# A change to a kernel

A Trainium2 kernel in Tile. Each change is traced through the code before it is run; then its result is given, and at the end why.

## The inputs

From the reference program:

~~~python
kernel_name = 'mk_decoder_postln_d2_seqx_r4_847a3f'
~~~

The reference program's inputs, by name, type and shape:

~~~text
x: float32 [16, 128, 512]
ctx_512: float32 [16, 128, 128]
L0_attn_wq: float32 [512, 512]
L0_attn_bq: float32 [512]
L0_attn_wk: float32 [128, 512]
L0_attn_bk: float32 [128]
L0_attn_wv: float32 [128, 512]
L0_attn_bv: float32 [128]
L0_attn_wo: float32 [512, 512]
L0_attn_bo: float32 [512]
L0_xattn_Wq: float32 [2048, 512]
L0_xattn_w_kc_q: float32 [16, 128, 384]
L0_xattn_w_kc_kv: float32 [16, 128, 128]
L0_xattn_W_qr: float32 [16, 384, 64]
L0_xattn_W_kr: float32 [16, 128, 64]
L0_xattn_Wo: float32 [512, 2048]
L0_ffn_w1: float32 [1408, 512]
L0_ffn_w2: float32 [1408, 512]
L0_ffn_w3: float32 [512, 1408]
L1_attn_Wqkv: float32 [512, 1536]
L1_attn_bqkv: float32 [1536]
L1_attn_Wout: float32 [512, 512]
L1_attn_bout: float32 [512]
L1_attn_slopes: float32 [16]
L1_xattn_Wq: float32 [512, 512]
L1_xattn_Wkv_expand: float32 [1024, 128]
L1_xattn_Wout: float32 [512, 512]
L1_ffn_gate_weight: float32 [8, 512]
L1_ffn_gate_up_weights: float32 [8, 704, 512]
L1_ffn_down_weights: float32 [8, 512, 352]
L1_ffn_shared_gate_up: float32 [1408, 512]
L1_ffn_shared_down: float32 [512, 704]
~~~

## The kernel

This version passes the check below.

~~~python
import math
from contextlib import ExitStack
import numpy as np
import concourse.bass as bass
import concourse.tile as tile
from concourse import mybir
from concourse._compat import with_exitstack
from concourse.masks import make_identity
F32 = mybir.dt.float32
AF = mybir.ActivationFunctionType
ALU = mybir.AluOpType
AX = mybir.AxisListType
P = 128
NB = 16
D = 512
KC = D // P
H = 16
HD = 32
KV = 4
DC = 128
R = 64
DCQ = 384
F0 = 1408
NF0 = F0 // P
E = 8
FE = 352
NX = E + 2
ECH = (128, 128, 96)
RAW = D + DCQ + 3 * R + DC + D
NEG = -1.0e30
EPS = 1e-5
@with_exitstack
def decoder_kernel(ctx: ExitStack, tc: tile.TileContext, a: dict, out: bass.AP):
    nc = tc.nc
    const = ctx.enter_context(tc.tile_pool(name="const", bufs=1))
    xp = ctx.enter_context(tc.tile_pool(name="x", bufs=1))
    small = ctx.enter_context(tc.tile_pool(name="small", bufs=6))
    pre = ctx.enter_context(tc.tile_pool(name="pre", bufs=2))
    psum = ctx.enter_context(tc.tile_pool(name="psum", bufs=1, space=bass.MemoryType.PSUM))
    banks = {"mm": 2, "sc": 3, "pt": 2, "av": 1}
    def bank(tag, shape, name):
        return psum.tile(shape, F32, tag=tag, name=name, bufs=banks[tag])
    ident = const.tile([P, P], F32, tag="ident", name="ident")
    make_identity(nc, ident)
    nhalf = const.tile([P, 1], F32, tag="nhalf", name="nhalf")
    nc.gpsimd.memset(nhalf, -0.5)
    ones = const.tile([P, P], F32, tag="ones", name="ones")
    nc.gpsimd.memset(ones, 1.0)
    def load_const(name, shape, src):
        t = const.tile(shape, F32, tag=name, name=name)
        nc.sync.dma_start(t, src)
        return t
    x = [xp.tile([P, D], F32, tag=f"x{b}", name=f"x{b}") for b in range(NB)]
    def load_x(b0, b1):
        for b in range(b0, b1):
            nc.sync.dma_start(x[b], a["x"][b])
    def bc(t, n):
        return t.unsqueeze(1).broadcast_to([t.shape[0], n, t.shape[1]])
    def spread(t, n):
        return t.unsqueeze(2).broadcast_to([t.shape[0], t.shape[1], n])
    def layernorm(b):
        st = small.tile([P, 6], F32, tag="st", name="st")
        nc.vector.bn_stats(st, x[b])
        mv = small.tile([P, 2], F32, tag="mv", name="mv")
        nc.vector.bn_aggr(mv, st)
        ve = small.tile([P, 1], F32, tag="ve", name="ve")
        nc.gpsimd.tensor_scalar(ve, mv[:, 1:2], EPS, None, ALU.add)
        rstd = small.tile([P, 1], F32, tag="rstd", name="rstd")
        nc.gpsimd.tensor_tensor(rstd, ve, nhalf, ALU.pow)
        nc.vector.tensor_scalar(x[b], x[b], mv[:, 0:1], rstd, ALU.subtract, ALU.mult)
    def transpose_x(xT, b, at):
        tr = bank("mm", [P, KC, P], "tr")
        for k in range(KC):
            nc.tensor.transpose(tr[:, k, :], x[b][:, k * P : (k + 1) * P], ident)
        nc.scalar.copy(xT[:, :, at : at + P], tr)
    def project_out(oT, wo, b):
        po = bank("mm", [P, D], "po")
        for c in range(KC):
            nc.tensor.matmul(po, lhsT=oT[:, c, :], rhs=wo[:, c, :], start=(c == 0), stop=(c == KC - 1))
        nc.vector.tensor_tensor(x[b], x[b], po, ALU.add)
        layernorm(b)
    class Pipeline:
        def __init__(self, lags):
            self.lags, self.items, self.n = lags, [], 0
        def step(self):
            for stage, lag in sorted(enumerate(self.lags), key=lambda s: s[1]):
                i = self.n - lag
                if 0 <= i < len(self.items):
                    self.items[i][stage]()
            self.n += 1
        def push(self, stages):
            self.items.append(stages)
            self.step()
        def drain(self):
            for _ in range(max(self.lags)):
                self.step()
    class Softmax:
        def __init__(self, pool, scores, mask):
            self.pool, self.scores, self.mask = pool, scores, mask
        def probabilities(self):
            sc = bank("sc", [P, 4, P], "sc")
            self.scores(sc)
            src = sc
            if self.mask is not None:
                src = self.pool.tile([P, 4, P], F32, tag="t", name="t", bufs=2)
                nc.vector.tensor_tensor(src, sc, bc(self.mask, 4), ALU.add)
            nmx = small.tile([P, 4], F32, tag="nmx", name="nmx")
            nc.vector.tensor_reduce(nmx, src, axis=AX.X, op=ALU.max, negate=True)
            sm = small.tile([P, 4], F32, tag="sm", name="sm")
            p = self.pool.tile([P, 4, P], F32, tag="p", name="p", bufs=3)
            for j in range(4):
                nc.scalar.activation(
                    p[:, j, :], src[:, j, :], AF.Exp, bias=nmx[:, j : j + 1], accum_out=sm[:, j : j + 1]
                )
            rs = small.tile([P, 4], F32, tag="rs", name="rs")
            nc.vector.reciprocal(rs, sm)
            nc.gpsimd.tensor_tensor(p, p, spread(rs, P), ALU.mult)
            self.p = p
        def transpose(self):
            pt = bank("pt", [P, 4, P], "pt")
            for j in range(4):
                nc.tensor.transpose(pt[:, j, :], self.p[:, j, :], ident)
            self.pT = self.pool.tile([P, 4, P], F32, tag="pT", name="pT", bufs=3)
            nc.vector.tensor_copy(self.pT, pt)
    GB = 4
    TG = GB * P
    NG = NB // GB
    raws = []
    def load_raw(i):
        t = pre.tile([P, 2, RAW], F32, tag="pre", name=f"raw{i}")
        nc.sync.dma_start(t, a["l0x_raw"][i].rearrange("p (h n) -> p h n", h=2))
        raws.append(t)
    with tc.tile_pool(name="p1", bufs=1) as p1:
        w = p1.tile([P, KC, 768], F32, tag="w", name="w")
        for k in range(KC):
            nc.sync.dma_start(w[:, k, :], a["l0a_wqkv"][:, k, :])
        load_x(0, 1)
        rc = p1.tile([P, 640], F32, tag="rc", name="rc")
        nc.sync.dma_start(rc, a["rope_c"].partition_broadcast(P))
        rsn = p1.tile([P, 640], F32, tag="rsn", name="rsn")
        nc.sync.dma_start(rsn, a["rope_s"].partition_broadcast(P))
        cols = p1.tile([P, 4, 5], F32, tag="cols", name="cols")
        nc.sync.dma_start(cols, a["l0a_cols"])
        load_x(1, GB)
        mask1 = load_const("mask1", [P, P], a["mask_add"])
        bv = p1.tile([P, P], F32, tag="bv", name="bv")
        nc.sync.dma_start(bv, a["l0a_bv"].partition_broadcast(P))
        bo = p1.tile([P, D], F32, tag="bo", name="bo")
        nc.sync.dma_start(bo, a["l0a_bo"].partition_broadcast(P))
        wo = p1.tile([P, KC, D], F32, tag="wo", name="wo")
        nc.sync.dma_start(wo, a["l0a_wo"])
        wr = p1.tile([P, KC, 640], F32, tag="wr", name="wr")
        halves = "p (h t d) -> p h t d"
        for k in range(KC):
            t1 = p1.tile([P, 640], F32, tag="t1", name="t1", bufs=2)
            wk4 = w[:, k, 0:640].rearrange(halves, t=2, d=16)
            s4 = rsn.rearrange(halves, t=2, d=16)
            t4 = t1.rearrange(halves, t=2, d=16)
            for t in range(2):
                nc.gpsimd.tensor_tensor(t4[:, :, t, :], wk4[:, :, 1 - t, :], s4[:, :, t, :], ALU.mult)
            nc.vector.tensor_tensor(wr[:, k, :], w[:, k, 0:640], rc, ALU.mult)
            nc.vector.tensor_tensor(wr[:, k, :], wr[:, k, :], t1, ALU.add)
        br = p1.tile([P, 5], F32, tag="br", name="br")
        b2 = p1.tile([P, 5], F32, tag="b2", name="b2")
        nc.vector.tensor_tensor(br, cols[:, 0, :], cols[:, 2, :], ALU.mult)
        nc.vector.tensor_tensor(b2, cols[:, 1, :], cols[:, 3, :], ALU.mult)
        nc.vector.tensor_tensor(br, br, b2, ALU.add)
        load_x(GB, NB)
        load_raw(0)
        load_raw(1)
        pipe = Pipeline((0, 2, 3))
        for g in range(NG):
            xT = p1.tile([P, KC, TG], F32, tag="xT", name="xT", bufs=2)
            for i in range(GB):
                transpose_x(xT, g * GB + i, i * P)
                nc.gpsimd.tensor_tensor(x[g * GB + i], x[g * GB + i], bo, ALU.add)
            qkT = p1.tile([P, 5, TG], F32, tag="qkT", name="qkT", bufs=2)
            for c in range(5):
                pq = bank("mm", [P, TG], "pq")
                for k in range(KC):
                    nc.tensor.matmul(
                        pq, lhsT=wr[:, k, c * P : (c + 1) * P], rhs=xT[:, k, :], start=(k == 0), stop=(k == KC - 1)
                    )
                nc.scalar.activation(qkT[:, c, :], pq, AF.Identity, bias=br[:, c : c + 1])
            pv = bank("mm", [P, GB, P], "pv")
            for i in range(GB):
                for k in range(KC):
                    nc.tensor.matmul(
                        pv[:, i, :], lhsT=xT[:, k, i * P : (i + 1) * P], rhs=w[:, k, 640:768],
                        start=(k == 0), stop=(k == KC - 1),
                    )
            v = p1.tile([P, GB, P], F32, tag="v", name="v", bufs=2)
            nc.vector.tensor_tensor(v, pv, bc(bv, GB), ALU.add)
            for i in range(GB):
                held = {}
                for c in range(KV):
                    rows = slice(c * HD, (c + 1) * HD)
                    toks = slice(i * P, (i + 1) * P)
                    def scores(sc, qkT=qkT, rows=rows, toks=toks):
                        for j in range(4):
                            nc.tensor.matmul(
                                sc[:, j, :], lhsT=qkT[rows, j, toks], rhs=qkT[rows, 4, toks], start=True, stop=True
                            )
                    s = Softmax(p1, scores, mask1)
                    def values(s=s, v=v, i=i, c=c, rows=rows, held=held, b=g * GB + i):
                        if c == 0:
                            held["av"] = bank("av", [P, KC, P], "av")
                        nc.tensor.matmul(held["av"][rows], lhsT=v[:, i, rows], rhs=s.pT, start=True, stop=True)
                        if c == KV - 1:
                            oT = p1.tile([P, KC, P], F32, tag="oT", name="oT", bufs=2)
                            nc.vector.tensor_copy(oT, held["av"])
                            project_out(oT, wo, b)
                    pipe.push((s.probabilities, s.transpose, values))
        pipe.drain()
    with tc.tile_pool(name="p2", bufs=1) as p2:
        GB2 = 2
        TG2 = GB2 * P
        wqr = p2.tile([P, KC, H * R], F32, tag="wqr", name="wqr")
        mT = [p2.tile([P, D], F32, tag=f"mT{h}", name=f"mT{h}") for h in range(H)]
        wkr = p2.tile([P, H * R], F32, tag="wkr", name="wkr")
        nc.sync.dma_start(wkr, a["l0x_wkr"])
        c2 = load_const("c2", [P, DC], a["rope2_c"])
        s2 = load_const("s2", [P, DC], a["rope2_s"])
        for i in range(H // 2):
            if i >= 2:
                load_raw(i)
            raw = raws[i]
            pc = bank("sc", [P, 2, R], "pc")
            for j in range(2):
                for q in range(3):
                    nc.tensor.matmul(
                        pc[:, j, :], lhsT=raw[:, j, D + q * P : D + (q + 1) * P],
                        rhs=raw[:, j, D + DCQ + q * R : D + DCQ + (q + 1) * R], start=(q == 0), stop=(q == 2),
                    )
            ch = p2.tile([P, 2, R], F32, tag="ch", name="ch", bufs=2)
            nc.vector.tensor_copy(ch, pc)
            for j in range(2):
                o = D + DCQ + 3 * R
                pm = bank("mm", [P, D], "pm")
                nc.tensor.matmul(pm, lhsT=raw[:, j, o : o + DC], rhs=raw[:, j, o + DC : o + DC + D], start=True, stop=True)
                nc.scalar.copy(mT[2 * i + j], pm)
            pg = bank("pt", [P, KC, 2, R], "pg")
            for k in range(KC):
                for j in range(2):
                    nc.tensor.matmul(
                        pg[:, k, j, :], lhsT=raw[:, j, k * P : (k + 1) * P], rhs=ch[:, j, :], start=True, stop=True
                    )
            nc.vector.tensor_copy(
                wqr[:, :, i * P : (i + 1) * P], pg.rearrange("p k j r -> p k (j r)")
            )
        pipe = Pipeline((0, 2, 3))
        for g in range(NB // GB2):
            ct = p2.tile([P, GB2, DC], F32, tag="ct", name="ct", bufs=2)
            nc.sync.dma_start(ct, a["ctx"][g * GB2 : (g + 1) * GB2].rearrange("b l d -> l b d"))
            kvr = p2.tile([P, GB2, DC], F32, tag="kvr", name="kvr", bufs=2)
            t2 = p2.tile([P, GB2, DC], F32, tag="t2", name="t2")
            hd = DC // 2
            nc.gpsimd.tensor_tensor(t2[:, :, 0:hd], ct[:, :, hd:DC], bc(s2[:, 0:hd], GB2), ALU.mult)
            nc.gpsimd.tensor_tensor(t2[:, :, hd:DC], ct[:, :, 0:hd], bc(s2[:, hd:DC], GB2), ALU.mult)
            nc.gpsimd.tensor_tensor(kvr, ct, bc(c2, GB2), ALU.mult)
            nc.gpsimd.tensor_tensor(kvr, kvr, t2, ALU.add)
            pk = bank("mm", [P, GB2, P], "pk")
            for i in range(GB2):
                nc.tensor.transpose(pk[:, i, :], kvr[:, i, :], ident)
            kvT = p2.tile([P, TG2], F32, tag="kvT", name="kvT")
            nc.scalar.copy(kvT, pk.rearrange("p b l -> p (b l)"))
            xT = p2.tile([P, KC, TG2], F32, tag="xT", name="xT", bufs=2)
            for i in range(GB2):
                transpose_x(xT, g * GB2 + i, i * P)
            qT = p2.tile([P, 8, TG2], F32, tag="qT", name="qT")
            kT = p2.tile([P, 8, TG2], F32, tag="kT", name="kT")
            for c in range(0, 8, 2):
                pq = bank("mm", [P, 2, TG2], "pq")
                for j in range(2):
                    for k in range(KC):
                        nc.tensor.matmul(
                            pq[:, j, :], lhsT=wqr[:, k, (c + j) * P : (c + j + 1) * P], rhs=xT[:, k, :],
                            start=(k == 0), stop=(k == KC - 1),
                        )
                nc.scalar.copy(qT[:, c : c + 2, :], pq)
                pk2 = bank("mm", [P, 2, TG2], "pk2")
                for j in range(2):
                    nc.tensor.matmul(
                        pk2[:, j, :], lhsT=wkr[:, (c + j) * P : (c + j + 1) * P], rhs=kvT, start=True, stop=True
                    )
                nc.vector.tensor_copy(kT[:, c : c + 2, :], pk2)
            for i in range(GB2):
                held = {}
                toks = slice(i * P, (i + 1) * P)
                for n in range(4):
                    par, c0 = n % 2, (n // 2) * 4
                    rows = slice(par * R, (par + 1) * R)
                    def scores(sc, qT=qT, kT=kT, rows=rows, toks=toks, c0=c0):
                        for j in range(4):
                            nc.tensor.matmul(
                                sc[:, j, :], lhsT=qT[rows, c0 + j, toks], rhs=kT[rows, c0 + j, toks],
                                start=True, stop=True,
                            )
                    s = Softmax(p2, scores, None)
                    def values(s=s, kvr=kvr, i=i, n=n, held=held, b=g * GB2 + i):
                        av = bank("av", [P, 4, P], "av")
                        nc.tensor.matmul(av, lhsT=kvr[:, i, :], rhs=s.pT, start=True, stop=True)
                        cc = p2.tile([P, 4, P], F32, tag="cc", name="cc", bufs=5)
                        nc.scalar.copy(cc, av)
                        held[n] = cc
                        if n == 3:
                            po = bank("mm", [P, D], "po")
                            for h in range(H):
                                m = 2 * (h // 8) + h % 2
                                nc.tensor.matmul(
                                    po, lhsT=held[m][:, (h // 2) % 4, :], rhs=mT[h], start=(h == 0), stop=(h == H - 1)
                                )
                            nc.vector.tensor_tensor(x[b], x[b], po, ALU.add)
                            layernorm(b)
                    pipe.push((s.probabilities, s.transpose, values))
        pipe.drain()
    p4w = tc.tile_pool(name="p4w", bufs=1)
    p4w_ = p4w.__enter__()
    with tc.tile_pool(name="p3", bufs=1) as p3:
        ws = []
        for n, (pool, tag) in enumerate(((pre, "pre"), (pre, "pre"), (p3, "w3"))):
            wt = pool.tile([P, F0 * KC], F32, tag=tag, name=f"ffn_w{n}")
            for q in range(4):
                cut = slice(q * F0, (q + 1) * F0)
                nc.sync.dma_start(wt[:, cut], a[f"l0f_w{n + 1}"][:, cut])
            part = p3.tile([P, 44], F32, tag="part", name="part", bufs=2)
            for q in range(4):
                nc.vector.tensor_reduce(
                    part[:, q * 11 : (q + 1) * 11],
                    wt[:, q * F0 : (q + 1) * F0].rearrange("p (m n) -> p m n", n=P),
                    axis=AX.X, op=ALU.add, apply_absolute_value=True,
                )
            one = small.tile([P, 1], F32, tag="one", name="one")
            nc.vector.tensor_reduce(one, part, axis=AX.X, op=ALU.add)
            ptot = bank("av", [P, 1], "ptot")
            nc.tensor.matmul(ptot, lhsT=ones, rhs=one, start=True, stop=True)
            th = small.tile([P, 1], F32, tag="th", name=f"th{n}")
            nth = small.tile([P, 1], F32, tag="nth", name=f"nth{n}")
            nc.vector.tensor_scalar(th, ptot, 1.0 / (D * F0), 1e-8, ALU.mult, ALU.add)
            nc.vector.tensor_scalar(nth, th, -0.5, None, ALU.mult)
            nc.vector.tensor_scalar(th, th, 0.5, None, ALU.mult)
            for q in range(4):
                cut = slice(q * F0, (q + 1) * F0)
                below = p3.tile([P, F0], F32, tag="below", name="below", bufs=2)
                nc.gpsimd.tensor_scalar(below, wt[:, cut], nth, -1.0, ALU.is_lt, ALU.mult)
                nc.vector.scalar_tensor_tensor(wt[:, cut], wt[:, cut], th, below, ALU.is_gt, ALU.add)
            ws.append(wt)
        w1, w2 = (t.rearrange("p (k f) -> p k f", k=KC) for t in ws[:2])
        w3 = ws[2].rearrange("p (f d) -> p f d", d=D)
        wq4 = p4w_.tile([P, KC, 3 * D], F32, tag="wq4", name="wq4")
        nc.sync.dma_start(wq4, a["l1a_wqkv"])
        wo4 = p4w_.tile([P, KC, D], F32, tag="wo4", name="wo4")
        nc.sync.dma_start(wo4, a["l1a_wo"])
        for g in range(NG):
            xT = p3.tile([P, KC, TG], F32, tag="xT", name="xT", bufs=2)
            for i in range(GB):
                transpose_x(xT, g * GB + i, i * P)
            hT = []
            for f in range(NF0):
                pa = bank("sc", [P, TG], "pa")
                pb = bank("pt", [P, TG], "pb")
                for dst, wt in ((pa, w1), (pb, w2)):
                    for k in range(KC):
                        nc.tensor.matmul(
                            dst, lhsT=wt[:, k, f * P : (f + 1) * P], rhs=xT[:, k, :],
                            start=(k == 0), stop=(k == KC - 1),
                        )
                sg = p3.tile([P, TG], F32, tag="sg", name="sg", bufs=2)
                nc.scalar.activation(sg, pa, AF.Sigmoid)
                ht = p3.tile([P, TG], F32, tag="hT", name="hT", bufs=NF0 + 3)
                nc.vector.tensor_tensor(ht, sg, pb, ALU.mult)
                hT.append(ht)
            for i in range(GB):
                b = g * GB + i
                po = bank("mm", [P, D], "po")
                for f in range(NF0):
                    nc.tensor.matmul(
                        po, lhsT=hT[f][:, i * P : (i + 1) * P], rhs=w3[:, f, :], start=(f == 0), stop=(f == NF0 - 1)
                    )
                nc.vector.tensor_tensor(x[b], x[b], po, ALU.add)
                layernorm(b)
    with tc.tile_pool(name="p4", bufs=1) as p4:
        diff = load_const("diff", [P, P], a["diff_t"])
        maskT = load_const("maskT", [P, P], a["mask_t"])
        nsl = p4.tile([P, H], F32, tag="nsl", name="nsl")
        nc.sync.dma_start(nsl, a["l1a_slopes"].partition_broadcast(P))
        nc.vector.tensor_scalar(nsl, nsl, -1.0, None, ALU.mult)
        bcol = p4.tile([P, 8], F32, tag="bcol", name="bcol")
        nc.sync.dma_start(bcol, a["l1a_bcol"])
        bv4 = p4.tile([P, D], F32, tag="bv4", name="bv4")
        nc.sync.dma_start(bv4, a["l1a_bv"].partition_broadcast(P))
        bo4 = p4.tile([P, D], F32, tag="bo4", name="bo4")
        nc.sync.dma_start(bo4, a["l1a_bo"].partition_broadcast(P))
        dec = []
        for j in range(4):
            dj = p4.tile([P, 4, P], F32, tag=f"dec{j}", name=f"dec{j}")
            for c in range(4):
                h = 4 * c + j
                nc.scalar.activation(dj[:, c, :], diff, AF.Exp, scale=nsl[:, h : h + 1])
            nc.gpsimd.tensor_tensor(dj, dj, bc(maskT, 4), ALU.mult)
            dec.append(dj)
        wqo5 = pre.tile([P, 2, KC, D], F32, tag="pre", name="wqo5")
        nc.sync.dma_start(wqo5, a["l1x_wqo"])
        wkv5 = pre.tile([P, 2 * D], F32, tag="pre", name="wkv5")
        nc.sync.dma_start(wkv5, a["l1x_wkv"])
        causal = load_const("causal", [P, P], a["causal"])
        pipe = Pipeline((0, 2))
        for g in range(NG):
            xT = p4.tile([P, KC, TG], F32, tag="xT", name="xT", bufs=2)
            for i in range(GB):
                transpose_x(xT, g * GB + i, i * P)
                nc.gpsimd.tensor_tensor(x[g * GB + i], x[g * GB + i], bo4, ALU.add)
            qkT = p4.tile([P, 8, TG], F32, tag="qkT", name="qkT", bufs=2)
            for c in range(8):
                pq = bank("pt", [P, TG], "pq")
                for k in range(KC):
                    nc.tensor.matmul(
                        pq, lhsT=wq4[:, k, c * P : (c + 1) * P], rhs=xT[:, k, :], start=(k == 0), stop=(k == KC - 1)
                    )
                nc.scalar.activation(qkT[:, c, :], pq, AF.Identity, bias=bcol[:, c : c + 1])
            vs = []
            for i in range(GB):
                pv = bank("pt", [P, D], "pv")
                for k in range(KC):
                    nc.tensor.matmul(
                        pv, lhsT=xT[:, k, i * P : (i + 1) * P], rhs=wq4[:, k, 2 * D : 3 * D],
                        start=(k == 0), stop=(k == KC - 1),
                    )
                v = p4.tile([P, D], F32, tag="v", name="v", bufs=6)
                nc.vector.tensor_tensor(v, pv, bv4, ALU.add)
                vs.append(v)
            for i in range(GB):
                held = {}
                toks = slice(i * P, (i + 1) * P)
                for j in range(4):
                    rows = slice(j * HD, (j + 1) * HD)
                    mine = {}
                    def scores(qkT=qkT, rows=rows, toks=toks, j=j, mine=mine):
                        sc = bank("sc", [P, 4, P], "sc")
                        for c in range(4):
                            nc.tensor.matmul(
                                sc[:, c, :], lhsT=qkT[rows, 4 + c, toks], rhs=qkT[rows, c, toks], start=True, stop=True
                            )
                        sT = p4.tile([P, 4, P], F32, tag="sT", name="sT", bufs=3)
                        nc.vector.tensor_tensor(sT, sc, dec[j], ALU.mult)
                        mine["sT"] = sT
                    def values(v=vs[i], rows=rows, j=j, mine=mine, held=held, b=g * GB + i):
                        if j == 0:
                            held["av"] = bank("av", [P, KC, P], "av")
                        for c in range(4):
                            h = 4 * c + j
                            nc.tensor.matmul(
                                held["av"][rows, c, :], lhsT=v[:, h * HD : (h + 1) * HD], rhs=mine["sT"][:, c, :],
                                start=True, stop=True,
                            )
                        if j == 3:
                            oT = p4.tile([P, KC, P], F32, tag="oT", name="oT", bufs=2)
                            nc.scalar.copy(oT, held["av"])
                            project_out(oT, wo4, b)
                    pipe.push((scores, values))
        pipe.drain()
    p4w.__exit__(None, None, None)
    moe = ctx.enter_context(tc.tile_pool(name="moe", bufs=2))
    experts = {}
    order = [E, E + 1] + list(range(E))
    def load_expert(n):
        if n < NX:
            t = moe.tile([P, KC * 2 * FE + 3 * D], F32, tag="ew", name=f"ew{n}")
            nc.sync.dma_start(t, a["l1f_w"][order[n]])
            experts[n] = t
    with tc.tile_pool(name="p5", bufs=1) as p5:
        gate = load_const("gate", [P, KC, E], a["l1f_gate"])
        irev = load_const("irev", [P, E], a["irev"])
        wq5, wo5 = wqo5[:, 0], wqo5[:, 1]
        pipe = Pipeline((0, 2, 3))
        for g in range(NG):
            ct = p5.tile([P, GB, DC], F32, tag="ct", name="ct", bufs=2)
            nc.sync.dma_start(ct, a["ctx"][g * GB : (g + 1) * GB].rearrange("b l d -> l b d"))
            if g == 0:
                load_expert(0)
                load_expert(1)
            pk = bank("mm", [P, GB, P], "pk")
            for i in range(GB):
                nc.tensor.transpose(pk[:, i, :], ct[:, i, :], ident)
            ctT = p5.tile([P, TG], F32, tag="ctT", name="ctT", bufs=2)
            nc.scalar.copy(ctT, pk.rearrange("p b l -> p (b l)"))
            xT = p5.tile([P, KC, TG], F32, tag="xT", name="xT", bufs=2)
            for i in range(GB):
                transpose_x(xT, g * GB + i, i * P)
            qT = p5.tile([P, KC, TG], F32, tag="qT", name="qT", bufs=2)
            kT = p5.tile([P, KC, TG], F32, tag="kT", name="kT", bufs=2)
            for c in range(KC):
                pq = bank("mm", [P, TG], "pq")
                for k in range(KC):
                    nc.tensor.matmul(
                        pq, lhsT=wq5[:, k, c * P : (c + 1) * P], rhs=xT[:, k, :], start=(k == 0), stop=(k == KC - 1)
                    )
                nc.scalar.mul(qT[:, c, :], pq, 1.0 / math.sqrt(HD))
                pk2 = bank("mm", [P, TG], "pk2")
                nc.tensor.matmul(pk2, lhsT=wkv5[:, c * P : (c + 1) * P], rhs=ctT, start=True, stop=True)
                nc.vector.tensor_copy(kT[:, c, :], pk2)
            vs = []
            for i in range(GB):
                pv = bank("mm", [P, D], "pv")
                nc.tensor.matmul(pv, lhsT=ctT[:, i * P : (i + 1) * P], rhs=wkv5[:, D : 2 * D], start=True, stop=True)
                v = p5.tile([P, D], F32, tag="v", name="v", bufs=6)
                nc.scalar.copy(v, pv)
                vs.append(v)
            for i in range(GB):
                held = {}
                toks = slice(i * P, (i + 1) * P)
                for j in range(4):
                    rows = slice(j * HD, (j + 1) * HD)
                    def scores(sc, qT=qT, kT=kT, rows=rows, toks=toks):
                        for c in range(4):
                            nc.tensor.matmul(
                                sc[:, c, :], lhsT=qT[rows, c, toks], rhs=kT[rows, c, toks], start=True, stop=True
                            )
                    s = Softmax(p5, scores, causal)
                    def values(s=s, v=vs[i], rows=rows, j=j, held=held, b=g * GB + i):
                        if j == 0:
                            held["av"] = bank("av", [P, KC, P], "av")
                        for c in range(4):
                            h = 4 * c + j
                            nc.tensor.matmul(
                                held["av"][rows, c, :], lhsT=v[:, h * HD : (h + 1) * HD], rhs=s.pT[:, c, :],
                                start=True, stop=True,
                            )
                        if j == 3:
                            oT = p5.tile([P, KC, P], F32, tag="oT", name="oT", bufs=2)
                            nc.scalar.copy(oT, held["av"])
                            project_out(oT, wo5, b)
                    pipe.push((s.probabilities, s.transpose, values))
        pipe.drain()
    with tc.tile_pool(name="p6", bufs=1) as p6:
        xTs = []
        pl = bank("av", [P, NB, E], "pl")
        for g in range(NG):
            xT = p6.tile([P, KC, TG], F32, tag=f"xT{g}", name=f"xT{g}")
            for i in range(GB):
                transpose_x(xT, g * GB + i, i * P)
            xTs.append(xT)
            for i in range(GB):
                for k in range(KC):
                    nc.tensor.matmul(
                        pl[:, g * GB + i, :], lhsT=xT[:, k, i * P : (i + 1) * P], rhs=gate[:, k, :],
                        start=(k == 0), stop=(k == KC - 1),
                    )
        def gt(name, shape=(P, NB, E)):
            return p6.tile(list(shape), F32, tag=name, name=name)
        lg, sc, top, eq, oh, comb = (gt(n) for n in ("lg", "gsc", "top", "eq", "oh", "comb"))
        m = gt("gm", (P, NB))
        nc.vector.tensor_reduce(m, pl, axis=AX.X, op=ALU.max)
        nc.vector.tensor_tensor(lg, pl, spread(m, E), ALU.subtract)
        nc.scalar.activation(sc, lg, AF.Exp)
        nc.vector.tensor_reduce(m, sc, axis=AX.X, op=ALU.add)
        nc.vector.reciprocal(m, m)
        nc.vector.tensor_tensor(sc, sc, spread(m, E), ALU.mult)
        for n in range(2):
            src = (sc, top)[n]
            nc.vector.tensor_reduce(m, src, axis=AX.X, op=ALU.max)
            nc.vector.tensor_tensor(eq, src, spread(m, E), ALU.is_equal)
            nc.vector.tensor_tensor(eq, eq, bc(irev, NB), ALU.mult)
            nc.vector.tensor_reduce(m, eq, axis=AX.X, op=ALU.max)
            nc.vector.tensor_tensor(oh, eq, spread(m, E), ALU.is_equal)
            if n == 0:
                nc.vector.scalar_tensor_tensor(top, oh, -2.0, sc, ALU.mult, ALU.add)
                nc.vector.tensor_tensor(comb, oh, sc, ALU.mult)
            else:
                nc.vector.tensor_tensor(oh, oh, sc, ALU.mult)
                nc.vector.tensor_tensor(comb, comb, oh, ALU.add)
        def hidden(n, g):
            gu = experts[n][:, 0 : KC * 2 * FE].rearrange("p (k f) -> p k f", k=KC)
            act = p6.tile([P, 3, TG], F32, tag="act", name="act", bufs=3)
            for m_, mw in enumerate(ECH):
                f0 = m_ * P
                pg = bank("sc", [P, TG], "pg")
                pu = bank("pt", [P, TG], "pu")
                for dst, off in ((pg, f0), (pu, FE + f0)):
                    for k in range(KC):
                        nc.tensor.matmul(
                            dst[:mw], lhsT=gu[:, k, off : off + mw], rhs=xTs[g][:, k, :],
                            start=(k == 0), stop=(k == KC - 1),
                        )
                sg = p6.tile([P, TG], F32, tag="sg", name="sg", bufs=3)
                nc.scalar.activation(sg[:mw], pg[:mw], AF.Silu)
                nc.vector.tensor_tensor(act[:mw, m_, :], sg[:mw], pu[:mw], ALU.mult)
            return act
        def down(n, g, act):
            e = order[n]
            dn = experts[n][:, KC * 2 * FE :].rearrange("p (m d) -> p m d", d=D)
            for i in range(GB):
                b = g * GB + i
                po = bank("mm", [P, D], "po")
                for m_, mw in enumerate(ECH):
                    nc.tensor.matmul(
                        po, lhsT=act[:mw, m_, i * P : (i + 1) * P], rhs=dn[:mw, m_, :],
                        start=(m_ == 0), stop=(m_ == 2),
                    )
                if e < E:
                    nc.vector.scalar_tensor_tensor(x[b], po, comb[:, b, e : e + 1], x[b], ALU.mult, ALU.add)
                else:
                    nc.vector.tensor_tensor(x[b], x[b], po, ALU.add)
                if n == NX - 1:
                    layernorm(b)
                    nc.sync.dma_start(out[b], x[b])
        pending = None
        for n in range(NX):
            for g in range(NG):
                act = hidden(n, g)
                if pending is not None:
                    down(*pending)
                if g == 0 and n >= 1:
                    load_expert(n + 1)
                pending = (n, g, act)
        down(*pending)
def _chunks(w):
    return w.reshape(-1, P, w.shape[1]).transpose(1, 0, 2)
def _constants():
    f = np.float32
    inv = f(1.0) / f(10000.0) ** (np.arange(0, HD, 2, dtype=f) / f(HD))
    ang = np.arange(H, dtype=f)[:, None] * inv[None]
    cos = np.concatenate([np.cos(ang), np.cos(ang)], 1)
    sin = np.concatenate([-np.sin(ang), np.sin(ang)], 1)
    def table(t):
        q = t.reshape(KV, KV, HD).transpose(1, 0, 2).reshape(-1) * f(HD**-0.5)
        return np.concatenate([q, t[:KV].reshape(-1)]).astype(f)
    inv2 = f(1.0) / f(10000.0) ** (np.arange(0, DC, 2, dtype=f) / f(DC))
    ang2 = np.arange(P, dtype=f)[:, None] * inv2[None]
    s2 = np.repeat(np.sin(ang2), 2, axis=1)
    s2[:, : DC // 2] *= -1
    i = np.arange(P)
    return {
        "rope_c": table(cos),
        "rope_s": table(sin),
        "rope2_c": np.repeat(np.cos(ang2), 2, axis=1).astype(f),
        "rope2_s": s2.astype(f),
        "mask_add": (i[None] <= i[:, None]).astype(f),
        "causal": np.where(i[None] <= i[:, None], f(0), f(NEG)).astype(f),
        "diff_t": np.maximum(i[None] - i[:, None], 0).astype(f),
        "mask_t": (i[None] >= i[:, None]).astype(f),
        "irev": np.tile(np.arange(E, 0, -1), (P, 1)).astype(f),
    }
def _layout(i):
    k = _constants()
    def by_group(t):
        return t.reshape(*t.shape[:-1], KV, KV, HD).swapaxes(-3, -2).reshape(t.shape)
    def halves(t):
        return t.reshape(-1, 2, HD // 2)[:, ::-1].reshape(-1)
    wqkv = np.concatenate([by_group(i["L0_attn_wq"].T), i["L0_attn_wk"].T, i["L0_attn_wv"].T], 1)
    bqk = np.concatenate([by_group(i["L0_attn_bq"]), i["L0_attn_bk"]])
    cols = [bqk, halves(bqk), k["rope_c"], k["rope_s"]]
    wo = by_group(i["L0_attn_wo"]).T
    kcq, wqr, kckv = i["L0_xattn_w_kc_q"], i["L0_xattn_W_qr"], i["L0_xattn_w_kc_kv"]
    heads = []
    for h in range(H):
        at = slice(h * P, (h + 1) * P)
        heads.append(np.concatenate([
            i["L0_xattn_Wq"][at],
            _chunks(kcq[h].T).reshape(P, -1),
            _chunks(wqr[h]).reshape(P, -1),
            kckv[h],
            i["L0_xattn_Wo"][:, at].T,
        ], 1))
    raw = np.stack([np.concatenate(heads[2 * n : 2 * n + 2], 1) for n in range(H // 2)])
    gu, dn, sgu, sdn = (
        i["L1_ffn_gate_up_weights"], i["L1_ffn_down_weights"], i["L1_ffn_shared_gate_up"], i["L1_ffn_shared_down"],
    )
    parts = [(gu[e], dn[e]) for e in range(E)]
    for s in range(2):
        at = slice(s * FE, (s + 1) * FE)
        parts.append((np.concatenate([sgu[: 2 * FE][at], sgu[2 * FE :][at]], 0), sdn[:, at]))
    ew = []
    for g, d in parts:
        rows = np.zeros((3 * P, D), np.float32)
        rows[:FE] = d.T
        ew.append(np.concatenate([_chunks(g.T).reshape(P, -1), _chunks(rows).reshape(P, -1)], 1))
    bqkv = i["L1_attn_bqkv"]
    out = {
        "x": i["x"],
        "ctx": i["ctx_512"],
        "l0a_wqkv": _chunks(wqkv),
        "l0a_cols": np.stack([c.reshape(5, P).T for c in cols], 1),
        "l0a_bv": i["L0_attn_bv"],
        "l0a_wo": _chunks(wo),
        "l0a_bo": i["L0_attn_bo"],
        "l0x_raw": raw,
        "l0x_wkr": i["L0_xattn_W_kr"].transpose(1, 0, 2).reshape(DC, H * R),
        "l0f_w1": _chunks(i["L0_ffn_w1"].T).reshape(P, -1),
        "l0f_w2": _chunks(i["L0_ffn_w2"].T).reshape(P, -1),
        "l0f_w3": _chunks(i["L0_ffn_w3"].T).reshape(P, -1),
        "l1a_wqkv": _chunks(i["L1_attn_Wqkv"]),
        "l1a_bcol": bqkv[: 2 * D].reshape(8, P).T,
        "l1a_bv": bqkv[2 * D :],
        "l1a_wo": _chunks(i["L1_attn_Wout"]),
        "l1a_bo": i["L1_attn_bout"],
        "l1a_slopes": i["L1_attn_slopes"],
        "l1x_wqo": np.stack([_chunks(i["L1_xattn_Wq"].T), _chunks(i["L1_xattn_Wout"].T)], 1),
        "l1x_wkv": i["L1_xattn_Wkv_expand"].T,
        "l1f_gate": _chunks(i["L1_ffn_gate_weight"].T),
        "l1f_w": np.stack(ew),
        **k,
    }
    return {n: np.ascontiguousarray(v) for n, v in out.items()}
def kernel(**inputs):
    import concourse.bacc as bacc
    from concourse.bass_utils import run_bass_kernel_spmd as run
    nc = bacc.Bacc("TRN2", target_bir_lowering=False, num_devices=1)
    laid = _layout({n: np.asarray(v) for n, v in inputs.items()})
    arrays, args = {}, {}
    for name, v in laid.items():
        arrays[f"in_{name}_dram"] = v
        args[name] = nc.dram_tensor(f"in_{name}_dram", v.shape, mybir.dt.from_np(v.dtype), kind="ExternalInput").ap()
    out = nc.dram_tensor("out_0_dram", (NB, P, D), F32, kind="ExternalOutput").ap()
    with tile.TileContext(nc) as tc:
        decoder_kernel(tc, args, out)
    r = run(nc, [arrays], core_ids=[0])
    return r.results[0]["out_0_dram"]
~~~

## The check

Each version is built for the chip and then run in the instruction-level simulator with its race detector on. The run must end, and the outputs must be finite and agree with the reference within bounds. A version can fail by a data race, a semaphore race, a deadlock, NaN or inf, wrong values, a read of memory that it has not written, or a refusal by the build. The simulator fills memory that was never written with NaN and refuses most reads of bytes that still belong to an earlier tile. Tile gives a tile its slot at its first write; tiles of one tag take their slots in the order in which the code first writes them, while other ready work may be reordered; a deadlock over slots is found when the kernel is built.

## Change 1, to the kernel above

~~~diff
--- before.py
+++ after.py
@@ -7,6 +7,7 @@
 from concourse._compat import with_exitstack
 from concourse.masks import make_identity
 F32 = mybir.dt.float32
+F32R = mybir.dt.float32r
 AF = mybir.ActivationFunctionType
 ALU = mybir.AluOpType
 AX = mybir.AxisListType
@@ -35,8 +36,9 @@
     const = ctx.enter_context(tc.tile_pool(name="const", bufs=1))
     xp = ctx.enter_context(tc.tile_pool(name="x", bufs=1))
     small = ctx.enter_context(tc.tile_pool(name="small", bufs=6))
-    pre = ctx.enter_context(tc.tile_pool(name="pre", bufs=2))
     psum = ctx.enter_context(tc.tile_pool(name="psum", bufs=1, space=bass.MemoryType.PSUM))
+    pre_pool = tc.tile_pool(name="pre", bufs=2)
+    pre = pre_pool.__enter__()
     banks = {"mm": 2, "sc": 3, "pt": 2, "av": 1}
     def bank(tag, shape, name):
         return psum.tile(shape, F32, tag=tag, name=name, bufs=banks[tag])
@@ -212,6 +214,39 @@
                             project_out(oT, wo, b)
                     pipe.push((s.probabilities, s.transpose, values))
         pipe.drain()
+    class Ternary:
+        def __init__(self, pool):
+            self.pool, self.w, self.part, self.th = pool, {}, {}, {}
+        def load(self, n, q, pool):
+            raw = pool.tile([P, F0], F32, tag="piece", name="piece", bufs=2)
+            nc.sync.dma_start(raw, a[f"l0f_w{n + 1}"][:, q * F0 : (q + 1) * F0])
+            return raw
+        def add(self, n, q):
+            raw = self.load(n, q, self.pool)
+            if q == 0:
+                self.part[n] = self.pool.tile([P, KC], F32, tag="part", name="part", bufs=2)
+            nc.vector.tensor_reduce(
+                self.part[n][:, q : q + 1], raw, axis=AX.X, op=ALU.add, apply_absolute_value=True
+            )
+            if q == KC - 1:
+                one = small.tile([P, 1], F32, tag="one", name="one")
+                nc.vector.tensor_reduce(one, self.part[n], axis=AX.X, op=ALU.add)
+                ptot = bank("mm", [P, 1], "ptot")
+                nc.tensor.matmul(ptot, lhsT=ones, rhs=one, start=True, stop=True)
+                th = const.tile([P, 2], F32, tag=f"th{n}", name=f"th{n}")
+                mean = small.tile([P, 1], F32, tag="mean", name="mean")
+                nc.vector.tensor_scalar(mean, ptot, 1.0 / (D * F0), 1e-8, ALU.mult, ALU.add)
+                nc.vector.tensor_scalar(th[:, 0:1], mean, 0.5, None, ALU.mult)
+                nc.vector.tensor_scalar(th[:, 1:2], mean, -0.5, None, ALU.mult)
+                self.th[n] = th
+        def cut(self, n, q, pool):
+            raw = self.load(n, q, pool)
+            if q == 0:
+                home = pre if n < 2 else pool
+                self.w[n] = home.tile([P, F0 * KC], F32R, tag="pre" if n < 2 else "w3", name=f"ffn_w{n}")
+            out = self.w[n][:, q * F0 : (q + 1) * F0]
+            nc.vector.tensor_scalar(out, raw, self.th[n][:, 1:2], None, ALU.is_lt)
+            nc.vector.scalar_tensor_tensor(out, raw, self.th[n][:, 0:1], out, ALU.is_gt, ALU.subtract)
     with tc.tile_pool(name="p2", bufs=1) as p2:
         GB2 = 2
         TG2 = GB2 * P
@@ -248,6 +283,9 @@
             nc.vector.tensor_copy(
                 wqr[:, :, i * P : (i + 1) * P], pg.rearrange("p k j r -> p k (j r)")
             )
+        tern = Ternary(p2)
+        todo = [lambda n=n, q=q: tern.add(n, q) for n in range(3) for q in range(KC)]
+        todo += [lambda n=n, q=q: tern.cut(n, q, p2) for n in range(2) for q in range(KC)]
         pipe = Pipeline((0, 2, 3))
         for g in range(NB // GB2):
             ct = p2.tile([P, GB2, DC], F32, tag="ct", name="ct", bufs=2)
@@ -285,6 +323,9 @@
                     )
                 nc.vector.tensor_copy(kT[:, c : c + 2, :], pk2)
             for i in range(GB2):
+                for _ in range(2):
+                    if g and todo:
+                        todo.pop(0)()
                 held = {}
                 toks = slice(i * P, (i + 1) * P)
                 for n in range(4):
@@ -314,71 +355,65 @@
                             layernorm(b)
                     pipe.push((s.probabilities, s.transpose, values))
         pipe.drain()
-    p4w = tc.tile_pool(name="p4w", bufs=1)
-    p4w_ = p4w.__enter__()
+    wq4 = []
     with tc.tile_pool(name="p3", bufs=1) as p3:
-        ws = []
-        for n, (pool, tag) in enumerate(((pre, "pre"), (pre, "pre"), (p3, "w3"))):
-            wt = pool.tile([P, F0 * KC], F32, tag=tag, name=f"ffn_w{n}")
-            for q in range(4):
-                cut = slice(q * F0, (q + 1) * F0)
-                nc.sync.dma_start(wt[:, cut], a[f"l0f_w{n + 1}"][:, cut])
-            part = p3.tile([P, 44], F32, tag="part", name="part", bufs=2)
-            for q in range(4):
-                nc.vector.tensor_reduce(
-                    part[:, q * 11 : (q + 1) * 11],
-                    wt[:, q * F0 : (q + 1) * F0].rearrange("p (m n) -> p m n", n=P),
-                    axis=AX.X, op=ALU.add, apply_absolute_value=True,
-                )
-            one = small.tile([P, 1], F32, tag="one", name="one")
-            nc.vector.tensor_reduce(one, part, axis=AX.X, op=ALU.add)
-            ptot = bank("av", [P, 1], "ptot")
-            nc.tensor.matmul(ptot, lhsT=ones, rhs=one, start=True, stop=True)
-            th = small.tile([P, 1], F32, tag="th", name=f"th{n}")
-            nth = small.tile([P, 1], F32, tag="nth", name=f"nth{n}")
-            nc.vector.tensor_scalar(th, ptot, 1.0 / (D * F0), 1e-8, ALU.mult, ALU.add)
-            nc.vector.tensor_scalar(nth, th, -0.5, None, ALU.mult)
-            nc.vector.tensor_scalar(th, th, 0.5, None, ALU.mult)
-            for q in range(4):
-                cut = slice(q * F0, (q + 1) * F0)
-                below = p3.tile([P, F0], F32, tag="below", name="below", bufs=2)
-                nc.gpsimd.tensor_scalar(below, wt[:, cut], nth, -1.0, ALU.is_lt, ALU.mult)
-                nc.vector.scalar_tensor_tensor(wt[:, cut], wt[:, cut], th, below, ALU.is_gt, ALU.add)
-            ws.append(wt)
-        w1, w2 = (t.rearrange("p (k f) -> p k f", k=KC) for t in ws[:2])
-        w3 = ws[2].rearrange("p (f d) -> p f d", d=D)
-        wq4 = p4w_.tile([P, KC, 3 * D], F32, tag="wq4", name="wq4")
-        nc.sync.dma_start(wq4, a["l1a_wqkv"])
-        wo4 = p4w_.tile([P, KC, D], F32, tag="wo4", name="wo4")
-        nc.sync.dma_start(wo4, a["l1a_wo"])
+        for q in range(KC):
+            tern.cut(2, q, p3)
+        w1, w2 = (tern.w[n].rearrange("p (k f) -> p k f", k=KC) for n in range(2))
+        w3 = tern.w[2].rearrange("p (f d) -> p f d", d=D)
+        def inputs(g):
+            xh = p3.tile([P, KC, TG], F32R, tag="xh", name="xh")
+            xl = p3.tile([P, KC, TG], F32R, tag="xl", name="xl")
+            for i in range(GB):
+                at = slice(i * P, (i + 1) * P)
+                tr = bank("mm", [P, KC, P], "tr")
+                for k in range(KC):
+                    nc.tensor.transpose(tr[:, k, :], x[g * GB + i][:, k * P : (k + 1) * P], ident)
+                nc.scalar.copy(xh[:, :, at], tr)
+                nc.vector.tensor_tensor(xl[:, :, at], tr, xh[:, :, at], ALU.subtract)
+            return xh, xl
+        xs = inputs(0)
         for g in range(NG):
-            xT = p3.tile([P, KC, TG], F32, tag="xT", name="xT", bufs=2)
-            for i in range(GB):
-                transpose_x(xT, g * GB + i, i * P)
-            hT = []
+            hs = []
             for f in range(NF0):
                 pa = bank("sc", [P, TG], "pa")
                 pb = bank("pt", [P, TG], "pb")
                 for dst, wt in ((pa, w1), (pb, w2)):
                     for k in range(KC):
-                        nc.tensor.matmul(
-                            dst, lhsT=wt[:, k, f * P : (f + 1) * P], rhs=xT[:, k, :],
-                            start=(k == 0), stop=(k == KC - 1),
-                        )
+                        for n in range(2):
+                            nc.tensor.matmul(
+                                dst, lhsT=wt[:, k, f * P : (f + 1) * P], rhs=xs[n][:, k, :],
+                                start=(k == 0 and n == 0), stop=(k == KC - 1 and n == 1),
+                            )
                 sg = p3.tile([P, TG], F32, tag="sg", name="sg", bufs=2)
                 nc.scalar.activation(sg, pa, AF.Sigmoid)
-                ht = p3.tile([P, TG], F32, tag="hT", name="hT", bufs=NF0 + 3)
+                ht = p3.tile([P, TG], F32, tag="ht", name="ht", bufs=2)
                 nc.vector.tensor_tensor(ht, sg, pb, ALU.mult)
-                hT.append(ht)
+                hh = p3.tile([P, TG], F32R, tag="hh", name="hh", bufs=NF0 + 1)
+                nc.scalar.copy(hh, ht)
+                hl = p3.tile([P, TG], F32R, tag="hl", name="hl", bufs=NF0 + 1)
+                nc.gpsimd.tensor_tensor(hl, ht, hh, ALU.subtract)
+                hs.append((hh, hl))
+            if g + 1 < NG:
+                xs = inputs(g + 1)
+            else:
+                for n in range(2):
+                    t = pre.tile([P, 2, 3 * D], F32, tag="pre", name=f"wq4{n}")
+                    nc.sync.dma_start(t, a["l1a_wqkv"][:, 2 * n : 2 * n + 2, :])
+                    wq4.append(t)
             for i in range(GB):
                 b = g * GB + i
                 po = bank("mm", [P, D], "po")
                 for f in range(NF0):
-                    nc.tensor.matmul(
-                        po, lhsT=hT[f][:, i * P : (i + 1) * P], rhs=w3[:, f, :], start=(f == 0), stop=(f == NF0 - 1)
-                    )
+                    for n in range(2):
+                        nc.tensor.matmul(
+                            po, lhsT=hs[f][n][:, i * P : (i + 1) * P], rhs=w3[:, f, :],
+                            start=(f == 0 and n == 0), stop=(f == NF0 - 1 and n == 1),
+                        )
                 nc.vector.tensor_tensor(x[b], x[b], po, ALU.add)
                 layernorm(b)
+    p5w = tc.tile_pool(name="p5w", bufs=1, side="right")
+    p5w_ = p5w.__enter__()
     with tc.tile_pool(name="p4", bufs=1) as p4:
         diff = load_const("diff", [P, P], a["diff_t"])
         maskT = load_const("maskT", [P, P], a["mask_t"])
@@ -399,9 +434,11 @@
                 nc.scalar.activation(dj[:, c, :], diff, AF.Exp, scale=nsl[:, h : h + 1])
             nc.gpsimd.tensor_tensor(dj, dj, bc(maskT, 4), ALU.mult)
             dec.append(dj)
-        wqo5 = pre.tile([P, 2, KC, D], F32, tag="pre", name="wqo5")
+        wo4 = p5w_.tile([P, KC, D], F32, tag="wo4", name="wo4")
+        nc.sync.dma_start(wo4, a["l1a_wo"])
+        wqo5 = p5w_.tile([P, 2, KC, D], F32, tag="wqo5", name="wqo5")
         nc.sync.dma_start(wqo5, a["l1x_wqo"])
-        wkv5 = pre.tile([P, 2 * D], F32, tag="pre", name="wkv5")
+        wkv5 = p5w_.tile([P, 2 * D], F32, tag="wkv5", name="wkv5")
         nc.sync.dma_start(wkv5, a["l1x_wkv"])
         causal = load_const("causal", [P, P], a["causal"])
         pipe = Pipeline((0, 2))
@@ -415,7 +452,7 @@
                 pq = bank("pt", [P, TG], "pq")
                 for k in range(KC):
                     nc.tensor.matmul(
-                        pq, lhsT=wq4[:, k, c * P : (c + 1) * P], rhs=xT[:, k, :], start=(k == 0), stop=(k == KC - 1)
+                        pq, lhsT=wq4[k // 2][:, k % 2, c * P : (c + 1) * P], rhs=xT[:, k, :], start=(k == 0), stop=(k == KC - 1)
                     )
                 nc.scalar.activation(qkT[:, c, :], pq, AF.Identity, bias=bcol[:, c : c + 1])
             vs = []
@@ -423,7 +460,7 @@
                 pv = bank("pt", [P, D], "pv")
                 for k in range(KC):
                     nc.tensor.matmul(
-                        pv, lhsT=xT[:, k, i * P : (i + 1) * P], rhs=wq4[:, k, 2 * D : 3 * D],
+                        pv, lhsT=xT[:, k, i * P : (i + 1) * P], rhs=wq4[k // 2][:, k % 2, 2 * D : 3 * D],
                         start=(k == 0), stop=(k == KC - 1),
                     )
                 v = p4.tile([P, D], F32, tag="v", name="v", bufs=6)
@@ -459,7 +496,7 @@
                             project_out(oT, wo4, b)
                     pipe.push((scores, values))
         pipe.drain()
-    p4w.__exit__(None, None, None)
+    pre_pool.__exit__(None, None, None)
     moe = ctx.enter_context(tc.tile_pool(name="moe", bufs=2))
     experts = {}
     order = [E, E + 1] + list(range(E))
@@ -532,6 +569,7 @@
                             project_out(oT, wo5, b)
                     pipe.push((s.probabilities, s.transpose, values))
         pipe.drain()
+    p5w.__exit__(None, None, None)
     with tc.tile_pool(name="p6", bufs=1) as p6:
         xTs = []
         pl = bank("av", [P, NB, E], "pl")
~~~

### Trace

**Step 1, hunks in order.**
- `F32R` is a new dtype name.
- `pre` is opened by hand after `psum`, with `bufs=2`.
- `Ternary` adds tags `piece` and `part`, `const` tiles `th0` to `th2`, `small` tag `mean`, and `ptot` on bank tag `mm`.
- In p2, `todo` is built, and two entries are popped per `i` once `g` is at least 1.
- p3 is rewritten: the third weight is cut there, `xh`/`xl` and `hh`/`hl` are F32R pairs, and `wq4` becomes two `pre` tiles loaded at the last `g`.
- `p5w` opens with `side="right"` and holds `wo4`, `wqo5` and `wkv5`; `p4w` is gone.
- p4 indexes `wq4[k // 2][:, k % 2, ...]`.
- `pre_pool` exits after p4, `p5w` after p5.

**Step 2, pool nesting.** Can a pool close out of order? The left SBUF order is const, x, small, pre, then p1, p2, p3 and p4 in turn. At `pre_pool.__exit__` p4 has closed, so `pre` is the top of the left side. `psum` is another memory. `moe` then opens on the left, p5 above it. `p5w` is alone on the right and exits after p5. If `side` places a pool at the other end, as its name says, the order holds; the printed lines do not show that parameter's definition.

**Step 3, space.** The Trainium skill gives about 208 KiB usable per partition, or 212992 bytes. The base is const near 4384, x 32768, small 9·32·6 = 1728: 38880. `pre` is 2·22528 = 45056, since RAW = 1728 gives only 13824. Together that is 83936.
- p2: the former tiles come to 107520 and `piece` adds 2·5632, `part` 64: 118848. Total 202784, about 10 KB spare.
- p3: 11264 + 22528 + 16384 + 4096 + 4096 + 2·24576 = 107520. Total 191456.
- p4: 84064 plus `p5w` 28672 gives 196672.
- p5: 38880 + moe 34816 + 28672 + 90112 = 192480.

Every phase fits.

**Step 4, the todo list.** Is every piece done before p3 reads `tern.w`? The list holds 12 adds and 8 cuts, 20 entries. Pops occur for g = 1..7, two `i`, two each: 28 chances. At g=1, i=0 come add(0,0) and add(0,1); at g=1, i=1 come add(0,2) and add(0,3), which sets `self.th[0]`. The adds end at g=3, the cuts run in g=4 and g=5. cut(0,0) therefore reads a threshold already written. The lambdas bind `n=n, q=q`, so late binding does not strike. `self.th[2]` lives in `const`, so the p3 cuts still find it.

**Step 5, ternary values.** The first instruction writes `out` = 1 where raw < −0.5·mean. The second computes (raw > 0.5·mean) − out, giving 1, 0 or −1, as the removed pair did. It reads and writes `out` with the same pattern, element for element, and `raw` is a separate tile. All inputs start at partition 0, so the quadrant hazard is absent. The mean keeps `1.0 / (D * F0)` and 1e-8. Could the changed sum order (1408 at once instead of 11 runs of 128) flip a weight? That moves the threshold by rounding only. At most a stray weight beside the threshold changes among 720896, small next to the outputs but not excluded by any line.

**Step 6, slots of `pre`.** First writes run raw0..raw7, ffn_w0, ffn_w1, wq40, wq41. ffn_w0 takes raw6's slot; raw6's last readers are the `pg` matmuls before the p2 loop. ffn_w1 follows raw7 likewise. wq40 needs ffn_w0 freed; its last readers are the `pa` matmuls of g=3, issued before the load's line. No cycle forms. The SP queue waits there, but what the group's remaining matmuls need is already loaded.

**Step 7, slots in p3.** `xh` and `xl` have one buffer each. `xs = inputs(g + 1)` stands after the f loop, so every reader of the old pair precedes it. It reads x of group g+1 while the later `po` loop alters only group g. `hh` and `hl` have 12 slots for 11 tiles per group: group 1's f=0 takes the spare and f=1 needs hs[0] of group 0, whose last readers are the `po` matmuls traced before group 1. `ht` with two buffers is read by ScalarE and GpSimd, neither of which waits on a later tile. The loops close.

**Step 8, PSUM.** `ptot` uses `mm`, two buffers. It is written by one matmul, read by one `tensor_scalar`, and no `mm` tile stays open across a pop. In `inputs`, ScalarE and VectorE both read `tr`; VectorE also reads `xh`, which orders it after ScalarE, so the bank collision of which the Trainium skill's PSUM page warns does not arise. `xl` takes one PSUM input and one SBUF input, legal there. For `pa`, start holds only at k=0, n=0 and stop only at k=3, n=1: eight matmuls in one group, closed before `pb` begins in its own bank. `po` runs 22 matmuls the same way.

**Step 9, F32R operands.** Does each matmul have both sides in F32R? w1, w2 and w3 are views of F32R tiles, `xs` and `hs` are F32R, and all are produced by engine writes to F32R tiles, not DMA. Weights −1, 0, 1 are exact. The high part plus residue restores nearly all fp32 bits, whichever way the simulator rounds. `hl` on GpSimd has only SBUF operands. No reduction writes F32R: the `tensor_reduce` outputs `part` and `one` are F32. Whether the builder takes mixed F32 and F32R elementwise inputs is not stated in the Trainium skill; both are 4-byte types.

**Step 10, moved weights.** `wq4[n]` holds chunks 2n and 2n+1; k=3 reads wq4[1][:, 1], right. `wo4` is loaded in p4's head before `project_out(oT, wo4, b)`. `wqo5[:, 0]` keeps its shape, and `p5w` is open through p5. `p5w` overlies bytes p2 and p3 used, from an offset of about 184,000, so the DMAs must wait for those tiles' release, which Tile tracks. `out` in `cut` is a local name, so the kernel's `out` is unharmed.

**Step 11, forecast.** No fault follows. The riskiest new access is the single-buffered `xh`/`xl` rewrite, closed by `xs = inputs(g + 1)` standing after the f loop. What remains open is acceptance of `side` and of F32R elementwise operands. A pass is expected.

Verdict before the run: it passes the check (chance of passing: 82 in 100).

### Result

The version passed the check. It also gave the right result on a Trainium2 chip.

## Why change 1 passed

A near version was refused by the build:

~~~text
ValueError: Not enough space for pool "p5" with 88 kb per partition, max_allocated=0 in MemoryType.SB. There was 71.875 kb per partition left
  Pool allocated at kernel.py:509
  line 755, in kernel: decoder_kernel(tc, args, out)
~~~

From that version to this one:

~~~diff
--- before.py
+++ after.py
@@ -37,6 +37,7 @@
     xp = ctx.enter_context(tc.tile_pool(name="x", bufs=1))
     small = ctx.enter_context(tc.tile_pool(name="small", bufs=6))
-    pre = ctx.enter_context(tc.tile_pool(name="pre", bufs=2))
     psum = ctx.enter_context(tc.tile_pool(name="psum", bufs=1, space=bass.MemoryType.PSUM))
+    pre_pool = tc.tile_pool(name="pre", bufs=2)
+    pre = pre_pool.__enter__()
     banks = {"mm": 2, "sc": 3, "pt": 2, "av": 1}
     def bank(tag, shape, name):
@@ -355,8 +356,4 @@
                     pipe.push((s.probabilities, s.transpose, values))
         pipe.drain()
-    p4w = tc.tile_pool(name="p4w", bufs=1, side="right")
-    p4w_ = p4w.__enter__()
-    wo4 = p4w_.tile([P, KC, D], F32, tag="wo4", name="wo4")
-    nc.sync.dma_start(wo4, a["l1a_wo"])
     wq4 = []
     with tc.tile_pool(name="p3", bufs=1) as p3:
@@ -416,5 +413,5 @@
                 nc.vector.tensor_tensor(x[b], x[b], po, ALU.add)
                 layernorm(b)
-    p5w = tc.tile_pool(name="p5w", bufs=1)
+    p5w = tc.tile_pool(name="p5w", bufs=1, side="right")
     p5w_ = p5w.__enter__()
     with tc.tile_pool(name="p4", bufs=1) as p4:
@@ -438,4 +435,6 @@
             nc.gpsimd.tensor_tensor(dj, dj, bc(maskT, 4), ALU.mult)
             dec.append(dj)
+        wo4 = p5w_.tile([P, KC, D], F32, tag="wo4", name="wo4")
+        nc.sync.dma_start(wo4, a["l1a_wo"])
         wqo5 = p5w_.tile([P, 2, KC, D], F32, tag="wqo5", name="wqo5")
         nc.sync.dma_start(wqo5, a["l1x_wqo"])
@@ -498,6 +497,6 @@
                     pipe.push((scores, values))
         pipe.drain()
-    p4w.__exit__(None, None, None)
-    moe = ctx.enter_context(tc.tile_pool(name="moe", bufs=2, side="right"))
+    pre_pool.__exit__(None, None, None)
+    moe = ctx.enter_context(tc.tile_pool(name="moe", bufs=2))
     experts = {}
     order = [E, E + 1] + list(range(E))
~~~

The place where the near version broke is SBUF space when `p5` opens. Per partition, const, x and small take 38880 bytes, `moe` 34816 and `p5w` 28672. `p5` needs 90112, exactly the 88 kb of the message. The sum is 192480, which fits.

It fits because `pre_pool.__exit__(None, None, None)` stands before `moe` opens and gives back `pre`'s 45056 bytes. The near version held `pre` to the end through `ctx.enter_context`. There 38880 + 45056 + 20480 for its smaller `p5w` + 34816 make 139232. Out of 212992 that leaves 73760, within 160 bytes of the reported 71.875 kb (73600), and 90112 does not fit. Its `p4w` had already closed.

The early exit depends on `side="right"`: with `p5w` on the left, opened after `pre` and needed through `p5`, `pre` would not be on top when it closes. That `side` selects the other end is read from its name and this build; closing out of order was not run. `wqo5` and `wkv5` had also left `pre` for `p5w`, so no live tile is lost by the exit.

The deciding rule comes from the message: a pool must fit in the bytes left by pools still open. The Trainium skill's figure of about 208 KiB usable agrees.

The trace in hindsight. Steps 2 and 3 decided it: `pre` is the top of the left side when it closes, and the p5 phase comes to 192480 bytes. Recounting p2 at 202784, p3 at 191456, p4 at 196672, the 20 list entries against 28 chances, the 12 slots for 11 tiles, and the 8 and 22 matmuls gives the same figures. The meaning of `side` rested on its name, as step 2 said. The result settles that the builder accepts `side` and mixed F32 and F32R elementwise operands, and that any weight moved by the new sum order stays within the bounds. The chip run was also right.

To carry over. When weights move from a long-lived pool into a new one, list the pools still open where each later large pool opens and add their bytes. Check also that a pool closed early has no later pool above it on its side.
